# A change to a kernel

A Trainium2 kernel in Tile for eight cores. Each change is traced through the code before it is run; then its result is given, and at the end why.

## The inputs

From the reference program:

~~~python
kernel_name = 'mk_prb_d1_jaxref_r8_5c60a5'
~~~

The reference program's inputs, by name, type and shape, before any split over the cores:

~~~text
L0_attn_x: bfloat16 [16, 256, 128]
L0_attn_Wq: bfloat16 [128, 128]
L0_attn_bq: bfloat16 [128]
L0_attn_Wk: bfloat16 [128, 128]
L0_attn_bk: bfloat16 [128]
L0_attn_Wv: bfloat16 [128, 128]
L0_attn_bv: bfloat16 [128]
L0_attn_Wo: bfloat16 [128, 128]
L0_attn_bo: bfloat16 [128]
L0_attn_R: bfloat16 [8, 8]
L0_ffn_router_w: bfloat16 [8, 128]
L0_ffn_w1: bfloat16 [8, 512, 128]
L0_ffn_b1: bfloat16 [8, 512]
L0_ffn_w2: bfloat16 [8, 128, 512]
L0_ffn_b2: bfloat16 [8, 128]
~~~

## The kernel

This version passes the check below.

~~~python
import math
from concourse import mybir
BF = mybir.dt.bfloat16
F32 = mybir.dt.float32
U32 = mybir.dt.uint32
AF = mybir.ActivationFunctionType
ALU = mybir.AluOpType
AX = mybir.AxisListType
ET = mybir.EngineType
E, NT, C = 8, 4, 128
MESH = ("core_a", "core_b", "hbm")
AG = "R p f -> S p R f"
def input_shard_spec():
    return {
        "L0_attn_x": (MESH, None, None),
        "L0_ffn_w1": (MESH, None, None),
        "L0_ffn_b1": (MESH, None),
        "L0_ffn_w2": (MESH, None, None),
    }
def kernel(tc, ins, outs):
    nc = tc.nc
    with tc.sbuf_pool(name="const", bufs=1) as cp, tc.sbuf_pool(name="work", bufs=1) as wp, \
            tc.sbuf_pool(name="hp", bufs=18) as hp, \
            tc.psum_pool(name="at", bufs=2) as atp, tc.psum_pool(name="hq", bufs=3) as hqp, \
            tc.psum_pool(name="yp", bufs=3) as yp:
        with tc.manual_schedule(engines={ET.PE, ET.Activation, ET.DVE, ET.Pool, ET.SP}):
            body(tc, nc, ins, outs, cp, wp, hp, atp, hqp, yp)
def body(tc, nc, ins, outs, cp, wp, hp, atp, hqp, yp):
    x = ins["L0_attn_x"]
    W = [ins["L0_attn_W" + s] for s in "qkvo"]
    bq, bk, bv, bo = (ins["L0_attn_b" + s] for s in "qkvo")
    R = ins["L0_attn_R"]
    rw = ins["L0_ffn_router_w"]
    w1, b1, w2, b2 = (ins["L0_ffn_" + s] for s in ("w1", "b1", "w2", "b2"))
    out = outs[0]
    D = C - 1
    nc.scalar.preload_act_table_set("natural_log_exp_and_others")
    x_sb = cp.tile([128, NT, C], BF, name="x_sb")
    w1n = cp.tile([128, 4, C], BF, name="w1n")
    w2n = cp.tile([128, 512], BF, name="w2n")
    wn = cp.tile([128, 4, C], BF, name="wn")
    b1n = cp.tile([128, 4], BF, name="b1n")
    rw_sb = cp.tile([E, C], BF, name="rw_sb")
    w1f = cp.tile([128, 4, C], BF, name="w1f")
    wf = cp.tile([128, 3, C], BF, name="wf")
    bG = cp.tile([128, NT, C], BF, name="bG")
    rr = cp.tile([128, 8], BF, name="rr")
    nc.sync.dma_start(out=x_sb[:, 0:2, :], in_=x[0, :, :].rearrange("(p j) c -> p j c", j=2))
    nc.scalar.dma_start(out=w1n[:], in_=w1[0, :, :].rearrange("(p j) c -> p j c", j=4))
    nc.sync.dma_start(out=x_sb[:, 2:4, :], in_=x[1, :, :].rearrange("(j p) c -> p j c", j=2))
    nc.scalar.dma_start(out=wn[:, 0, :], in_=W[0][:, :])
    nc.sync.dma_start(out=wn[:, 1, :], in_=W[1][:, :])
    nc.sync.dma_start(out=rw_sb[:], in_=rw[:, :])
    nc.sync.dma_start(out=rr[:], in_=R[:, :].rearrange("(o d) m -> o d m", o=1).broadcast_to([16, 8, 8]))
    nc.sync.dma_start(out=w2n[:], in_=w2[0, :, :])
    nc.sync.dma_start(out=wn[:, 2, :], in_=W[2][:, :])
    ones = cp.tile([128, 128], BF, name="ones")
    nc.vector.memset(ones[:], 1.0)
    nc.gpsimd.dma_start(out=b1n[:], in_=b1[0, :].rearrange("(p j) -> p j", j=4))
    ident = cp.tile([128, 128], BF, name="ident")
    nc.gpsimd.affine_select(out=ident[:], in_=ones[:], compare_op=ALU.is_equal, fill=0.0, base=0, pattern=[[-1, 128]], channel_multiplier=1)
    bqkv = cp.tile([128, 3], BF, name="bqkv")
    for k, bb in enumerate((bq, bk, bv)):
        nc.gpsimd.dma_start(out=bqkv[:, k:k + 1], in_=bb[:].rearrange("(p o) -> p o", o=1))
    warm = cp.tile([128, 512], BF, name="warm")
    nc.vector.memset(warm[:], 1.0)
    eps = cp.tile([128, 1], F32, name="eps")
    nc.vector.memset(eps[:], 1e-5)
    eps8 = cp.tile([128, 1], F32, name="eps8")
    nc.vector.memset(eps8[:], 1e-8)
    xn = wp.tile([128, NT, C], BF, name="xn")
    nc.vector.memset(xn[:, :, D:C], 1.0)
    gateb = wp.tile([128, NT, 32], BF, name="gateb")
    nc.vector.memset(gateb[:], 0.0)
    nc.vector.memset(gateb[:, :, 8:9], 1.0)
    nc.vector.memset(bG[:], 0.0)
    nc.sync.dma_start(out=wn[:, 3, :], in_=W[3][:, :])
    for t in range(NT):
        nc.sync.dma_start(out=bG[t * 32:t * 32 + 8, t, :], in_=b2[:, :])
        nc.sync.dma_start(out=bG[t * 32 + 8:t * 32 + 9, t, :], in_=bo[:].rearrange("(o c) -> o c", o=1))
    w1o = wp.tile([128, 512], BF, name="w1o")
    w1a = [wp.tile([128, E, 256], BF, name="w1a%d" % k) for k in range(2)]
    w2a = wp.tile([128, E, 512], BF, name="w2a")
    every0 = [wp.tile([64, 8, 256], BF, name="every0%d" % k) for k in range(2)]
    every2 = wp.tile([64, 8, 256], BF, name="every2")
    every3 = [wp.tile([32, 8, 256], BF, name="every3%d" % k) for k in range(2)]
    with tc.collective(replica_groups=[list(range(8))], shared_outs=[w1a[0][:], w1a[1][:], w2a[:], every0[0][:], every0[1][:], every2[:], every3[0][:], every3[1][:]], sems=8) as cc:
        bd = cp.tile([128, 16, 8], BF, name="bd")
        def warmup(n, cols=512):
            ps = atp.tile([128, 512], F32, name="wps", tag="at")
            for _ in range(n):
                nc.tensor.matmul(ps[:, 0:cols], lhsT=ones[:], rhs=warm[:, 0:cols], start=True, stop=True)
        warmup(4)
        def tr(ps, srcs, at=0):
            for i, s in enumerate(srcs):
                nc.tensor.transpose(ps[:, at + i * 128:at + (i + 1) * 128], s, ident[:])
        def tps(pool, tag):
            return pool.tile([128, 1024], BF, name="tps", tag=tag)
        xT = wp.tile([128, 512], BF, name="xT")
        xnT = wp.tile([128, 512], BF, name="xnT")
        warmup(4, 128)
        st = wp.tile([128, NT, 6], F32, name="st")
        mv = wp.tile([128, NT, 2], F32, name="mv")
        rstd = wp.tile([128, NT, 1], F32, name="rstd")
        lnv = wp.tile([128, NT, 1], F32, name="lnv")
        for t in range(2):
            nc.vector.bn_stats(st[:, t, :], x_sb[:, t, :])
        for t in range(2):
            nc.vector.bn_aggr(mv[:, t, :], st[:, t, :])
        def gather(k, dst, src, pat=AG):
            inc = cc.remote_dma_broadcast_einops(dst, src, remote_sem=cc.sems[k], repeat=pat, **({} if pat is AG else {"sizes": {"j": 2}}))
            cc.wait_inc(cc.sems[k], inc, acquire=[dst])
        nc.vector.tensor_tensor(w1f[:, 0:2, 0:D], w1n[:, 0:2, D:C].broadcast_to([128, 2, D]), w1n[:, 0:2, 0:D], ALU.subtract)
        nc.vector.tensor_scalar(w1f[:, :, D:C], b1n[:].rearrange("p (j o) -> p j o", o=1), -1.0, None, ALU.mult)
        nc.scalar.activation(lnv[:, 0:2, :], mv[:, 0:2, 1:2], AF.Ln, bias=eps[:])
        nc.scalar.activation(w1f[:, 2, 0:D], w1n[:, 2, 0:D], AF.Identity, bias=w1n[:, 2, D:C], scale=-1.0)
        nc.scalar.activation(rstd[:, 0:2, :], lnv[:, 0:2, :], AF.Exp, scale=-0.5)
        nc.gpsimd.tensor_tensor(w1f[:, 3, 0:D], w1n[:, 3, D:C].broadcast_to([128, D]), w1n[:, 3, 0:D], ALU.subtract)
        ps1 = [tps(hqp, "h"), tps(hqp, "h")]
        for k in range(2):
            tr(ps1[k], [w1f[:, 2 * k + j, :] for j in range(2)])
        psx = tps(yp, "y")
        tr(psx, [x_sb[:, t, :] for t in range(NT)])
        nc.scalar.copy(w1o[:, 0:256], ps1[0][:, 0:256])
        gather(0, w1a[0][:], w1o[:, 0:256])
        nc.scalar.copy(w1o[:, 256:512], ps1[1][:, 0:256])
        gather(1, w1a[1][:], w1o[:, 256:512])
        nc.gpsimd.affine_select(out=bd[:], in_=ones[:].rearrange("p (h m) -> p h m", m=8), compare_op=ALU.is_ge, fill=0.0, base=0, pattern=[[-8, 16], [0, 8]], channel_multiplier=1)
        nc.gpsimd.affine_select(out=bd[:], in_=bd[:], compare_op=ALU.is_ge, fill=0.0, base=7, pattern=[[8, 16], [0, 8]], channel_multiplier=-1)
        bdf = bd[:].rearrange("p h m -> p (h m)")
        warmup(4, 128)
        for t in range(2, 4):
            nc.vector.bn_stats(st[:, t, :], x_sb[:, t, :])
        for t in range(2, 4):
            nc.vector.bn_aggr(mv[:, t, :], st[:, t, :])
        nc.scalar.activation(lnv[:, 2:4, :], mv[:, 2:4, 1:2], AF.Ln, bias=eps[:])
        nc.scalar.activation(rstd[:, 2:4, :], lnv[:, 2:4, :], AF.Exp, scale=-0.5)
        def fold(a, b):
            nc.vector.tensor_tensor(wf[:, a:b, 0:D], wn[:, a:b, 0:D], wn[:, a:b, D:C].broadcast_to([128, b - a, D]), ALU.subtract)
            nc.vector.tensor_copy(wf[:, a:b, D:C], bqkv[:, a:b].rearrange("p (k o) -> p k o", o=1))
        def normalize(t):
            nc.vector.tensor_scalar(xn[:, t, 0:D], x_sb[:, t, 0:D], mv[:, t, 0:1], rstd[:, t, :], ALU.subtract, ALU.mult)
        fold(0, 2)
        for t in range(NT):
            normalize(t)
        fold(2, 3)
        bdr = cp.tile([128, 16, 8], BF, name="bdr")
        nc.gpsimd.tensor_mul(bdr[:], bd[:], rr[:].rearrange("p (o m) -> p o m", o=1).broadcast_to([128, 16, 8]))
        bdrf = bdr[:].rearrange("p h m -> p (h m)")
        bdneg = cp.tile([128, 128], BF, name="bdneg")
        nc.gpsimd.tensor_scalar(bdneg[:], bdf, -0.5, None, ALU.mult)
        isq = 1.0 / math.sqrt(8.0)
        wT = cp.tile([128, 264], BF, name="wT")
        wqT, wkT, rwT = wT[:, 0:128], wT[:, 128:256], wT[:, 256:264]
        ps5 = tps(atp, "at")
        nc.tensor.transpose(ps5[:, 256:264], rw_sb[:], ident[0:8, 0:8])
        tr(ps5, [wf[:, 0, :], wf[:, 1, :]])
        nc.scalar.copy(wT[:], ps5[:, 0:264])
        ps4 = tps(atp, "at")
        tr(ps4, [xn[:, 0, :], xn[:, 1, :]])
        nc.scalar.copy(xnT[:, 0:256], ps4[:, 0:256])
        ps4 = tps(hqp, "h")
        tr(ps4, [xn[:, 2, :], xn[:, 3, :]])
        nc.vector.tensor_copy(xnT[:, 256:512], ps4[:, 0:256])
        nc.scalar.copy(xT[:], psx[:, 0:512])
        t2 = [wp.tile([128, 512], BF, name="t2%d" % b) for b in range(2)]
        def squares(b):
            ps = atp.tile([128, 512], F32, name="pskq", tag="at")
            for k, wt in enumerate((wkT, wqT)):
                nc.tensor.matmul(ps[:, k * 256:(k + 1) * 256], lhsT=wt, rhs=xnT[:, b * 256:(b + 1) * 256], start=True, stop=True)
            nc.scalar.activation(t2[b][:], ps[:], AF.Square, scale=isq)
        squares(0)
        w2v = w2n[:].rearrange("c (p j) -> c j p", j=4)
        ps2 = tps(hqp, "h")
        tr(ps2, [w2v[:, j, :] for j in range(4)])
        w2w = wp.tile([128, 768], BF, name="w2w")
        w2o, woT, wvT = w2w[:, 0:512], w2w[:, 512:640], w2w[:, 640:768]
        iota8 = cp.tile([128, NT, 2, E], U32, name="iota8")
        nc.gpsimd.iota(iota8[:].rearrange("p t k e -> p (t k) e"), pattern=[[0, 2 * NT], [1, E]], base=0, channel_multiplier=0)
        nc.vector.tensor_copy(w2o, ps2[:, 0:512])
        gather(2, w2a[:], w2o)
        lgs = wp.tile([128, NT + 1, E], F32, name="lgs")
        lg = yp.tile([128, 512], F32, name="lg", tag="y")
        for t in range(NT):
            nc.tensor.matmul(lg[:, t * 8:t * 8 + 8], lhsT=xT[:, t * 128:(t + 1) * 128], rhs=rwT, start=True, stop=True)
        nc.tensor.matmul(lg[:, 32:40], lhsT=ones[:], rhs=rwT, start=True, stop=True)
        nc.vector.tensor_copy(lgs[:].rearrange("p t e -> p (t e)"), lg[:, 0:40])
        bc = [128, NT, E]
        lo = wp.tile([128, NT, E], F32, name="lo")
        nc.gpsimd.tensor_tensor(lo[:], lgs[:, NT:NT + 1, :].broadcast_to(bc), mv[:, :, 0:1].broadcast_to(bc), ALU.mult)
        nc.gpsimd.tensor_tensor(lo[:], lgs[:, 0:NT, :], lo[:], ALU.subtract)
        nc.gpsimd.tensor_tensor(lo[:], lo[:], rstd[:].broadcast_to(bc), ALU.mult)
        squares(1)
        wR = cp.tile([128, 2, 128], BF, name="wR")
        wrp = yp.tile([128, 512], F32, name="wrp", tag="y")
        for k in range(2):
            nc.tensor.matmul(wrp[:, k * 128:(k + 1) * 128], lhsT=wf[:, k, :], rhs=bdrf, start=True, stop=True)
        nc.vector.tensor_scalar(wR[:].rearrange("p a b -> p (a b)"), wrp[:, 0:256], isq, None, ALU.mult)
        hs = {}
        DV = (12, 15) + tuple(range(17, 32, 2))
        xb = wp.tile([128, 2, C], F32, name="xb")
        gB = wp.tile([128, 2, E, 128], BF, name="gB")
        xg = wp.tile([128, 2, E, 128], BF, name="xg")
        ysum = {}
        gd = nc.dram_tensor("gate_rows", [2, E, 128], BF, kind="Internal")
        acc = wp.tile([128, NT, C], F32, name="acc")
        mine = wp.tile([128, NT, C], BF, name="mine")
        units = [(e, t) for e in range(E) for t in (0, 1)] + [(e, 2) for e in range(E)] + [(e, 3) for e in range(E)]
        halves = [(e, 0) for e in range(5)] + [(e, 1) for e in range(5)] + [(e, k) for e in range(5, E) for k in range(2)]
        state = {"h": 0, "y": 0}
        def h_next(eng=None):
            i = state["h"]
            state["h"] += 1
            early = i < 12 and i % 2
            ps = (yp if early else hqp).tile([128, 512], F32, name="hps", tag="y" if early else "h")
            h = hp.tile([128, 512], BF, name="h", tag="hs")
            if i < 16:
                e, k = halves[i]
                for j in range(2):
                    nc.tensor.matmul(ps[:, j * 256:(j + 1) * 256], lhsT=w1a[k][:, e, j * 128:(j + 1) * 128], rhs=xnT[:, 0:256], start=True, stop=True)
                for t in range(2):
                    hs[e, t, k] = [h[:, j * 256 + t * 128:j * 256 + t * 128 + 128] for j in range(2)]
            else:
                e, t = units[i]
                for j in range(4):
                    js = slice(j * 128, (j + 1) * 128)
                    nc.tensor.matmul(ps[:, js], lhsT=w1a[j // 2][:, e, j % 2 * 128:j % 2 * 128 + 128], rhs=xg[:, t - 2, e, :], start=True, stop=True)
                for k in range(2):
                    hs[e, t, k] = [h[:, (2 * k + j) * 128:(2 * k + j + 1) * 128] for j in range(2)]
            eng = eng or ("v" if i in DV else "s")
            if eng == "s":
                nc.scalar.activation(h[:], ps[:], AF.Relu, scale=-1.0)
            else:
                nc.vector.tensor_scalar(h[:], ps[:], -1.0, 0.0, ALU.mult, ALU.max)
        ak = atp.tile([128, 512], F32, name="ak", tag="at")
        def kproj(b):
            for j in range(2):
                t = 2 * b + j
                sl = slice(t * 128, (t + 1) * 128)
                nc.tensor.matmul(ak[:, sl], lhsT=xnT[:, sl], rhs=wR[:, 1, :], start=True, stop=False)
                nc.tensor.matmul(ak[:, sl], lhsT=t2[b][:, j * 128:(j + 1) * 128], rhs=bdneg[:], start=False, stop=True)
        h_next("v")
        h_next("s")
        kproj(0)
        top = wp.tile([128, NT, 8], F32, name="top")
        tix = wp.tile([128, NT, 8], U32, name="tix")
        for t in range(NT):
            nc.vector.max(top[:, t, :], lo[:, t, :])
        for t in range(NT):
            nc.vector.max_index(tix[:, t, :], top[:, t, :], lo[:, t, :])
        pe_ = wp.tile([128, NT, E], F32, name="pe_")
        nc.gpsimd.tensor_tensor(pe_[:], lo[:], top[:, :, 0:1].broadcast_to(bc), ALU.subtract)
        ps5 = tps(hqp, "h")
        tr(ps5, [wn[:, 3, :], wf[:, 2, :]])
        nc.vector.tensor_copy(w2w[:, 512:768], ps5[:, 0:256])
        msk2 = wp.tile([128, NT, 2, E], F32, name="msk2")
        nc.vector.tensor_tensor(msk2[:], iota8[:], tix[:, :, 0:2].rearrange("p t (k o) -> p t k o", o=1).broadcast_to([128, NT, 2, E]), ALU.is_equal)
        msk = wp.tile([128, NT, E], F32, name="msk")
        nc.gpsimd.tensor_tensor(msk[:], msk2[:, :, 0, :], msk2[:, :, 1, :], ALU.add)
        h_next("v")
        kproj(1)
        kp = wp.tile([128, 512], BF, name="kp")
        nc.scalar.activation(kp[:], ak[:], AF.Exp)
        nc.scalar.activation(pe_[:], pe_[:], AF.Exp)
        aq = atp.tile([128, 512], F32, name="aq", tag="at")
        for b in range(2):
            sl = slice(b * 256, (b + 1) * 256)
            nc.tensor.matmul(aq[:, sl], lhsT=wR[:, 0, :], rhs=xnT[:, sl], start=True, stop=False)
            nc.tensor.matmul(aq[:, sl], lhsT=bdneg[:], rhs=t2[b][:, 256:512], start=False, stop=True)
        qp = wp.tile([128, 512], BF, name="qp")
        gate = wp.tile([128, NT, E], F32, name="gate")
        ssum = wp.tile([128, NT], F32, name="ssum")
        den = wp.tile([128, NT, 1], F32, name="den")
        denf = den[:].rearrange("p t o -> p (t o)")
        pm = wp.tile([128, NT, E], F32, name="pm")
        nc.gpsimd.tensor_tensor(pm[:], pe_[:], msk[:], ALU.mult)
        nc.vector.reduce_sum(ssum[:], pe_[:], AX.X)
        h_next("s")
        h_next("s")
        nc.vector.reduce_sum(denf, pm[:], AX.X)
        h_next("s")
        nc.vector.scalar_tensor_tensor(denf, ssum[:], 1e-9, denf, ALU.mult, ALU.add)
        h_next("v")
        nc.vector.reciprocal(den[:], den[:])
        nc.vector.tensor_tensor(gate[:], pm[:], den[:].broadcast_to(bc), ALU.mult)
        nc.gpsimd.tensor_copy(gateb[:, :, 0:8], gate[:])
        vv = wp.tile([128, NT, C], BF, name="vv")
        vps = yp.tile([128, 512], F32, name="vps", tag="y")
        for t in range(NT):
            sl = slice(t * 128, (t + 1) * 128)
            nc.tensor.matmul(vps[:, sl], lhsT=xnT[:, sl], rhs=wvT, start=True, stop=True)
        nc.vector.tensor_copy(vv[:].rearrange("p t c -> p (t c)"), vps[:])
        h_next("s")
        h_next("v")
        h_next("s")
        def y_next():
            i = state["y"]
            state["y"] += 1
            e, t = units[i]
            if t < 2:
                y = yp.tile([128, C], F32, name="y", tag="y")
            else:
                y = ysum[t]
            for j in range(4):
                js = slice(j * 128, (j + 1) * 128)
                nc.tensor.matmul(y[:], lhsT=hs[e, t, j // 2][j % 2], rhs=w2a[:, e, js], start=(t < 2 and j == 0), stop=(j == 3 and (t < 2 or e == E - 1)))
            g = gate[:, t, e:e + 1]
            if t >= 2:
                if e == E - 1:
                    nc.vector.tensor_tensor(mine[:, t, :], y[:], x_sb[:, t, :], ALU.add)
            elif e == 0:
                nc.vector.tensor_scalar(acc[:, t, :], y[:], g, None, ALU.mult)
            else:
                dst = mine if e == E - 1 else acc
                nc.vector.scalar_tensor_tensor(dst[:, t, :], y[:], g, acc[:, t, :], ALU.mult, ALU.add)
            tail = out[:, :, :].rearrange("(r b) (h p j) c -> b h p r (j c)", b=2, h=2, j=2)
            if i in (12, 13):
                nc.gpsimd.tensor_tensor(acc[:, t, :], acc[:, t, :], xb[:, t, :], ALU.add)
            if i == 15:
                for k in range(2):
                    ps = slice(k * 64, (k + 1) * 64)
                    gather(3 + k, every0[k][:], mine[ps, 0:2, :].rearrange("p t c -> p (t c)"))
                    nc.sync.dma_start(out=out[:, :, :].rearrange("(r b) (p j) c -> b p r (j c)", b=2, j=2)[0, ps], in_=every0[k][:])
            elif i == 23:
                gather(5, every2[:], mine[:, 2, :], "R (p j) f -> S p R (j f)")
                nc.sync.dma_start(out=tail[1, 0], in_=every2[:])
            elif i == 31:
                for k in range(2):
                    gather(6 + k, every3[k][:], mine[k * 64:(k + 1) * 64, 3, :], "R (p j) f -> S p R (j f)")
                for k, eng in enumerate((nc.sync, nc.scalar)):
                    eng.dma_start(out=tail[1, 1, k * 32:(k + 1) * 32], in_=every3[k][:])
        def attention_out():
            G = wp.tile([128, 128], BF, name="G")
            ps6 = tps(atp, "at")
            tr(ps6, [gateb[:].rearrange("p t e -> p (t e)")])
            nc.scalar.copy(G[:], ps6[:, 0:128])
            for k in range(2):
                nc.sync.dma_start(out=gd[k, :, :], in_=G[64 + k * 32:72 + k * 32, :])
            for k in range(2):
                nc.sync.dma_start(out=gB[:, k, :, :], in_=gd[k:k + 1, :, :].broadcast_to([128, E, 128]))
            for k in range(2):
                nc.gpsimd.tensor_tensor(xg[:, k, :, :], gB[:, k, :, :], xnT[:, 256 + k * 128:384 + k * 128].rearrange("p (o t) -> p o t", o=1).broadcast_to([128, E, 128]), ALU.mult)
            yield
            nc.scalar.activation(qp[:], aq[:], AF.Exp)
            kvps = atp.tile([128, 512], F32, name="kvps", tag="at")
            for b in range(2):
                for j in range(2):
                    t = b * 2 + j
                    nc.tensor.matmul(kvps[:, b * 128:(b + 1) * 128], lhsT=vv[:, t, :], rhs=kp[:, t * 128:(t + 1) * 128], start=(j == 0), stop=(j == 1))
            kvb = wp.tile([128, 2, 128], BF, name="kvb")
            nc.vector.tensor_mul(kvb[:], kvps[:, 0:256].rearrange("p (b f) -> p b f", b=2), bdf.rearrange("p (o f) -> p o f", o=1).broadcast_to([128, 2, 128]))
            yield
            zps = atp.tile([128, 512], F32, name="zps", tag="at")
            nc.tensor.matmul(zps[:], lhsT=bdf, rhs=qp[:], start=True, stop=True)
            z = wp.tile([128, 512], F32, name="z")
            zr = wp.tile([128, 512], BF, name="zr")
            nc.scalar.activation(z[:], zps[:], AF.Ln, bias=eps8[:])
            yield
            mps = atp.tile([128, 512], F32, name="mps", tag="at")
            for b in range(2):
                nc.tensor.matmul(mps[:, b * 128:(b + 1) * 128], lhsT=kvb[:, b, :], rhs=woT, start=True, stop=True)
            kvo = wp.tile([128, 256], BF, name="kvo")
            nc.scalar.activation(zr[:], z[:], AF.Exp, scale=-1.0)
            nc.vector.tensor_copy(kvo[:], mps[:, 0:256])
            yield
            qn = wp.tile([128, 512], BF, name="qn")
            nc.vector.tensor_mul(qn[:], qp[:], zr[:])
            yield
            def base(dst, t, stop):
                nc.tensor.matmul(dst, lhsT=G[:], rhs=bG[:, t, :], start=True, stop=False)
                nc.tensor.matmul(dst, lhsT=qn[:, t * 128:(t + 1) * 128], rhs=kvo[:, t // 2 * 128:t // 2 * 128 + 128], start=False, stop=stop)
            bps = atp.tile([128, 256], F32, name="base", tag="at")
            for t in range(2):
                base(bps[:, t * 128:(t + 1) * 128], t, True)
            nc.vector.tensor_tensor(xb[:], bps[:].rearrange("p (t c) -> p t c", t=2), x_sb[:, 0:2, :], ALU.add)
            yield
            for t in (2, 3):
                ysum[t] = atp.tile([128, C], F32, name="ysum", tag="at")
                base(ysum[t][:], t, False)
            yield
        ao, due = attention_out(), [1, 2, 4, 6, 8, 9, 12]
        while state["y"] < 32:
            lag = state["h"] - state["y"]
            if state["h"] < 32:
                h_next()
            y_next()
            if due and state["y"] >= due[0]:
                due.pop(0)
                next(ao)
            if lag > 4 and state["y"] < 32 and state["y"] % 2 == 0:
                y_next()
~~~

## The check

Each version is built for the chip and then run in the instruction-level simulator with its race detector on. The run must end, and the outputs must be finite and agree with the reference within bounds. A version can fail by a data race, a semaphore race, a deadlock, NaN or inf, wrong values, a read of memory that it has not written, or a refusal by the build. The simulator fills memory that was never written with NaN and refuses most reads of bytes that still belong to an earlier tile. Tile gives a tile its slot at its first write; tiles of one tag take their slots in the order in which the code first writes them, while other ready work may be reordered; a deadlock over slots is found when the kernel is built.

## Change 1, to the kernel above

~~~diff
--- before.py
+++ after.py
@@ -283,7 +283,7 @@
         h_next("v")
         nc.vector.reciprocal(den[:], den[:])
         nc.vector.tensor_tensor(gate[:], pm[:], den[:].broadcast_to(bc), ALU.mult)
-        nc.gpsimd.tensor_copy(gateb[:, :, 0:8], gate[:])
+        nc.vector.tensor_copy(gateb[:, :, 0:8], gate[:])
         vv = wp.tile([128, NT, C], BF, name="vv")
         vps = yp.tile([128, 512], F32, name="vps", tag="y")
         for t in range(NT):
@@ -338,8 +338,6 @@
                 nc.sync.dma_start(out=gd[k, :, :], in_=G[64 + k * 32:72 + k * 32, :])
             for k in range(2):
                 nc.sync.dma_start(out=gB[:, k, :, :], in_=gd[k:k + 1, :, :].broadcast_to([128, E, 128]))
-            for k in range(2):
-                nc.gpsimd.tensor_tensor(xg[:, k, :, :], gB[:, k, :, :], xnT[:, 256 + k * 128:384 + k * 128].rearrange("p (o t) -> p o t", o=1).broadcast_to([128, E, 128]), ALU.mult)
             yield
             nc.scalar.activation(qp[:], aq[:], AF.Exp)
             kvps = atp.tile([128, 512], F32, name="kvps", tag="at")
@@ -374,17 +372,20 @@
                 base(bps[:, t * 128:(t + 1) * 128], t, True)
             nc.vector.tensor_tensor(xb[:], bps[:].rearrange("p (t c) -> p t c", t=2), x_sb[:, 0:2, :], ALU.add)
             yield
+            for k, eng in enumerate((nc.vector, nc.gpsimd)):
+                eng.tensor_tensor(xg[:, k, :, :], gB[:, k, :, :], xnT[:, 256 + k * 128:384 + k * 128].rearrange("p (o t) -> p o t", o=1).broadcast_to([128, E, 128]), ALU.mult)
+            yield
             for t in (2, 3):
                 ysum[t] = atp.tile([128, C], F32, name="ysum", tag="at")
                 base(ysum[t][:], t, False)
             yield
-        ao, due = attention_out(), [1, 2, 4, 6, 8, 9, 12]
+        ao, due = attention_out(), [1, 2, 4, 6, 7, 8, 10, 12]
         while state["y"] < 32:
             lag = state["h"] - state["y"]
-            if state["h"] < 32:
+            if state["h"] < 32 and not (state["h"] == 16 and (len(due) > 1 or state["y"] < 11)):
                 h_next()
             y_next()
-            if due and state["y"] >= due[0]:
+            while due and state["y"] >= due[0]:
                 due.pop(0)
                 next(ao)
             if lag > 4 and state["y"] < 32 and state["y"] % 2 == 0:
~~~

### Trace

1. The diff, hunk by hunk.
   - Hunk 1: the `gateb[:, :, 0:8]` copy from `gate` moves from `nc.gpsimd` to `nc.vector`. It is [128, 4, 8], F32 to BF, both in SBUF.
   - Hunk 2: the two Pool multiplies that write `xg[:, k]` leave the first section of `attention_out`. The DMAs `G` to `gd` to `gB` stay there.
   - Hunk 3: the same multiplies return after the `xb` section, k=0 on DVE and k=1 on Pool, followed by a new `yield`.
   - Hunk 3 also: `due` becomes [1, 2, 4, 6, 7, 8, 10, 12], `h_next` gets a guard at h=16, and `if due` becomes `while due`. This touches the order of `at`, `h`, `y` and `hs` tiles.

2. The gateb copy. The writer of the operand is `nc.vector.tensor_tensor(gate[:], pm[:], den[:]...)`, just ahead on DVE. The Trainium skill says that the Vector engine's DRAIN does not make a same-engine read-after-write safe. Does anything order the pair? `gate` is a Tile tile, so its tracked read-after-write dependency gets a generated semaphore. The destination was set by `nc.vector.memset(gateb[:], 0.0)` and the column-8 memset. The reader is `tr(ps6, [gateb...])` on PE, which depends on all three writes. A cast copy in SBUF is legal on DVE. Closed.

3. Generator steps. Yields now come after: (1) gd/gB, (2) kvb, (3) z, (4) kvo, (5) qn, (6) xb, (7) xg, (8) ysum. That is eight yields against eight entries of `due`, so `next(ao)` is called eight times and never reaches StopIteration.

4. The loop by hand. Calls of `h_next` before it: v, s, v, then s, s, s, v, then s, v, s, giving h=10 and y=0.
   - Trip 1: h=11, y=1, next 1; y is odd, so no extra unit.
   - Trip 2: lag 10, h=12, y=2, next 2, extra y=3.
   - Trip 3: lag 9, h=13, y=4, next 3, extra y=5.
   - Trip 4: lag 8, h=14, y=6, next 4, extra y=7.
   - Trip 5: lag 8-1=7, h=15, y=8; `while` takes entries 7 and 8, so next 5 and next 6; extra y=9.
   - Trip 6: lag 6, h=16, y=10, next 7 (xg), extra y=11.
   - Trip 7: lag 5, h=16, `due`=[12], y=11. The guard's bracket is false, so h tile 16 is made and h=17; y=12, next 8 (ysum); extra y=13.
   - Trip 8: lag 4, h=18, y=14, no extra.
   - Then one of each per trip: h=20 with y=16, up to h=32 with y=28; four last trips bring y to 32.
   The guard never skips a trip, so it cannot spin the loop.

5. Is `xg` read before it is written? The first reader is `h_next` with i=16 in trip 7: `rhs=xg[:, t - 2, e, :]` with t=2. Both `xg` halves are written in trip 6, earlier in program order, so the read gets a true dependency on DVE. i=24 reads `xg[:, 1]`, written by Pool in trip 6. Had h=16 been passed before next 7, NaN would follow; trip 7 closes that.

6. Are `hs` and the unit inputs in time? Units 0 and 1 read halves 0 and 5, made before the loop. Unit 9 reads halves 4 and 9, both made. Unit 10 (e=5) runs in trip 6 and reads halves 10 and 11, present since h=12. Unit 12 (e=6) runs in trip 7 and reads 12 and 13. Units 14 and 15 read 14 and 15. Unit 16 runs with h=21, and the last unit 31 with h=32. With `bufs=18`, h tile 18 (trip 9) needs tile 0, last read by unit 1. Tile 31 needs tile 13, last read by unit 13. Both are long past.

7. `xb` and `acc`. Next 6 writes `xb` in trip 5; units 12 and 13 read it on Pool in trips 7 and 8. The Pool add of `acc[:, t, :]` follows the DVE write of that unit and precedes the read by units 14 and 15, all on tracked tiles. Nothing is read early.

8. PSUM tag `at`, two slots. First-write order is `ps6`, `kvps`, `zps`, `mps`, `base`, `ysum`, `ysum`, the order of the sections as before. Does running next 5 and 6 together make a cycle? `base` needs `zps` free, released by the `Ln` in section 3. `qn` on DVE waits for `zr` on ACT (section 4) and is ahead of `xb` on DVE; PE's base matmuls wait for `qn`, and `xb` waits for them. PE's earlier work is unit 7, whose DVE evacuation is ahead of `qn`. The chain runs one way. The two `ysum` tiles need `mps` (released by `kvo`) and `base` (released by `xb`), both issued by trip 5. The `ysum` groups open with `start=True` in trip 7, before unit 16 adds with `start=False`, each in its own slot. No cycle.

9. DVE stalls on `xg[:, 0]` until `gB` lands. Could that wait depend on later DVE work? `gB` comes from `gd`, from `G`, from the ACT copy of `ps6`, from `gateb`, whose DVE copy is now far ahead. On ACT, the `G` copy stands behind Relu of h tiles up to 10 only. SP carries the `gd` and `gB` transfers with no later unit needed. So the stall ends, and units 10 onward proceed; `yp` tiles waiting on DVE only wait longer.

10. Operands of the new DVE multiply. Inputs are `gB[:, 0]` and a broadcast view of `xnT[:, 256:384]`, both BF in SBUF starting at partition 0, output BF [128, 8, 128]. The quadrant hazard for two SBUF inputs needs different start quadrants, absent here. The k=1 partner on Pool may contend for the shared port, which the Trainium skill describes as a blocking lock, hence time only. Halves k=0 and k=1 write disjoint bytes. `xnT` slices are unchanged: 256:384 for t=2 and 384:512 for t=3.

11. The collectives. Gather 3 and 4 still come at unit 15, 5 at unit 23, 6 and 7 at unit 31, with their own semaphores and destinations. The Pool work moved later (`xg[:, 1]`) sits before all of these. How the wait lines of `cc` are placed is not printed, but no line of them changed.

12. Weighing. No fault was found. The riskiest access is h tile 16 reading `xg` after its writer moved to section 7; trip 6 issues that section, and trip 7 makes the tile. The arithmetic is the same products with the same BF outputs. The forecast is a pass, with a small remainder for slot pressure or unseen builder behaviour.

Verdict before the run: it passes the check (chance of passing: 92 in 100).

### Result

The version passed the check.

## Why change 1 passed

A near version read memory that it had not written, or went out of bounds:

~~~text
concourse.bass_interp.WorkerFailure: Worker process crashed during simulation: 1 (exit code 1), 2 (exit code 1), 4 (exit code 1), 5 (exit code 1), 6 (exit code 1), 7 (exit code 1), 8 (exit code 1)
Worker 1 raised RuntimeError: Attempt to read data for sbuf tensor xg_300 (id: 52) accessed memory that's uninitialized
(The other workers' errors are in this exception's `raised`, and on stderr.)
~~~

From that version to this one:

~~~diff
--- before.py
+++ after.py
@@ -383,8 +383,8 @@
         while state["y"] < 32:
             lag = state["h"] - state["y"]
-            if state["h"] < 32 and not (state["h"] == 16 and state["y"] < 11):
+            if state["h"] < 32 and not (state["h"] == 16 and (len(due) > 1 or state["y"] < 11)):
                 h_next()
             y_next()
-            if due and state["y"] >= due[0]:
+            while due and state["y"] >= due[0]:
                 due.pop(0)
                 next(ao)
~~~

The rule follows from dependencies being tracked in program order: a tile read that is issued before any write of that tile has no write to depend on. The weak place is `h_next` for i=16, which reads `xg[:, t - 2, e, :]` with t=2, after the change moved both writes of `xg` into the generator's seventh section.

In this version, trip 5 ends its first `y_next` at y=8. `while due and state["y"] >= due[0]:` consumes 7 and 8 together, so the `xb` section is issued there. Trip 6 reaches y=10 and issues the `xg` section with h=16. Trip 7 makes tile 16, after both writes in program order.

In the near version, `if` consumes one entry per trip: trip 5 takes 7, and trip 6 takes 8 although y is already 10. Trip 7 starts with h=16, y=11 and `due` [10, 12]. The older guard's `state["y"] < 11` is false, so tile 16 is issued; the `xg` section follows only after y=12. That matches the message's `xg_300` "uninitialized".

The added `len(due) > 1` would hold tile 16 through that trip with `if` retained (not run). With `while`, `due` is [12] there, so the guard never bites and the `while` alone keeps the order.

On a chip. No chip run of this version is shown, and a pass in the simulator leaves that open.

The trace in hindsight. The forecast was right. Steps 4 and 5 decided it: next 7 in trip 6, tile 16 in trip 7. The counts of h, y, `due`, tiles and slots hold on recount.

One false clause: step 5's "NaN would follow". The near version issued tile 16 before next 7, and the simulator raised "accessed memory that's uninitialized" instead of yielding NaN.

The pass settles, for the simulator, the slot chain of step 8 and the collectives of step 11. Step 11's "is not printed" is too strong: `gather` prints `cc.wait_inc(cc.sems[k], inc, acquire=[dst])` right after each broadcast. That call holds no engine; this core's later accesses of `dst` wait for the count, and the change leaves them as they were.

To carry over. When a writer moves to a later section of a generator driven by a list of thresholds, run the driver loop by hand and check whether a trip that advances the counter by two leaves a threshold pending past the first reader's issue.
